# A change to a kernel

A Trainium2 kernel in Tile. Each change is traced through the code before it is run; then its result is given, and at the end why.

## The inputs

The reference program's inputs, by name, type and shape:

~~~text
L0_attn_x: float32 [8, 512, 128]
L0_attn_w_qkv: float32 [384, 128]
L0_attn_w_out: float32 [128, 128]
L0_ffn_w1_w: float32 [512, 128]
L0_ffn_w1_s: float32 [512]
L0_ffn_w2_w: float32 [512, 128]
L0_ffn_w2_s: float32 [512]
L0_ffn_h1_w: float32 [512, 512]
L0_ffn_h1_s: float32 [512]
L0_ffn_h2_w: float32 [512, 512]
L0_ffn_h2_s: float32 [512]
L0_ffn_w3_w: float32 [128, 512]
L0_ffn_w3_s: float32 [128]
L1_attn_Wq: float32 [128, 1024]
L1_attn_Wk: float32 [128, 1024]
L1_attn_Wv: float32 [128, 1024]
L1_attn_W_pre_th: float32 [16, 16]
L1_attn_W_post_th: float32 [16, 16]
L1_attn_mem_k: float32 [16, 4, 64]
L1_attn_mem_v: float32 [16, 4, 64]
L1_attn_head_scale_params: float32 [1, 16, 1, 1]
L1_attn_Wg: float32 [128, 1024]
L1_attn_bg: float32 [1024]
L1_attn_Wo: float32 [1024, 128]
L1_ffn_gate_w: float32 [16, 128]
L1_ffn_w1: float32 [16, 64, 128]
L1_ffn_w3: float32 [16, 64, 128]
L1_ffn_w2: float32 [16, 128, 64]
L1_ffn_sw1: float32 [64, 128]
L1_ffn_sw3: float32 [64, 128]
L1_ffn_sw2: float32 [128, 64]
~~~

## The kernel

This version passes the check below. Parts that the changes do not touch are left out, as marked.

~~~python
import math
from contextlib import ExitStack
import concourse.bass as bass
import concourse.tile as tile
from concourse import mybir
from concourse.bass import ds, ts
from concourse._compat import with_exitstack
F32 = mybir.dt.float32
F32R = mybir.dt.float32r
BF16 = mybir.dt.bfloat16
AF = mybir.ActivationFunctionType
ALU = mybir.AluOpType
AX = mybir.AxisListType
PSUM = bass.MemoryType.PSUM
P = 128
B, S, D = 8, 512, 128
NT = S // P
# ... lines 18 to 24 left out
H1, DH = 16, 64
NC = H1 * DH // P
NMEM = 4
TOPK = 64
QK_SCALE = 10.0
GI = P // H1
NG = P // GI
NE, EH = 16, 64
NEC = NE * EH // P
# ... lines 34 to 41 left out
    def pool(self, ctx, name, bufs=1, side="left", space=None):
# ... lines 43 to 61 left out
        for lo in range(0, n, 512):
# ... lines 63 to 70 left out
        for src, at in self.pieces(stage, name, shape):
# ... lines 72 to 74 left out
        hi = pool.tile(shape, F32R, tag=f"{name}_hi", name=f"{name}_hi")
        lo = pool.tile(shape, F32R, tag=f"{name}_lo", name=f"{name}_lo")
        for src, at in self.pieces(stage, name, shape):
# ... lines 78 to 92 left out
        hi = sb.tile([P, S], F32R, tag="xT_hi", name=f"xTh{name}")
        lo = sb.tile([P, S], F32R, tag="xT_lo", name=f"xTl{name}")
# ... lines 95 to 99 left out
        st = pool.tile([P, NT, 6], F32, tag="ln_st", name=f"ln_st{name}", bufs=2)
# ... lines 101 to 112 left out
class Rotary(Phase):
    def run(self, ctx, xa, then):
        tc, nc = self.tc, self.nc
        V, A, G = nc.vector, nc.scalar, nc.gpsimd
        wp = self.pool(ctx, "a0w")
        sb = self.pool(ctx, "a0", 2)
        ps = self.pool(ctx, "a0p", 2, space=PSUM)
# ... lines 120 to 173 left out
                    hi = sb.tile([P, S], F32R, tag="hi", name=f"{what}h{b}", bufs=1)
                    lo = sb.tile([P, S], F32R, tag="lo", name=f"{what}l{b}", bufs=1)
# ... lines 176 to 203 left out
        def maxima(b, m, r, a0):
# ... lines 205 to 208 left out
            if (r, a0) == (0, 0):
                live[b, m, "nm"] = sb.tile([P, NT, 4], F32, tag="nm", name=f"nm{b}_{m}")
            nm = live[b, m, "nm"]
# ... lines 212 to 234 left out
        def weights(b, h):
# ... lines 236 to 239 left out
            for tiles in ((0,), (1,), (2, 3)):
                p = ps.tile([P, S], F32, tag="st", name=f"st{b}_{h}_{tiles[0]}", bufs=3)
                lo = first[tiles[0]]
                hi = lo
                for t in tiles:
                    at, n = first[t] - lo, S - t * P
# ... lines 246 to 268 left out
        def divide(b, r):
# ... lines 270 to 275 left out
            rec = sb.tile([P, H0], F32, tag="rec", name=f"rec{b}_{r}")
# ... lines 277 to 333 left out
class FeedForward(Phase):
# ... lines 335 to 339 left out
        self.s3 = self.load(wp, "s3", [P, 1])
# ... lines 341 to 346 left out
    def run(self, ctx, side, xa, xs, then):
        nc = self.nc
        V, A, G = nc.vector, nc.scalar, nc.gpsimd
        sb = self.pool(ctx, "ff", 1, side)
        ps = self.pool(ctx, "ffp", 6, space=PSUM)
        ident, unroot, sc, s3 = self.ident, self.unroot, self.sc, self.s3
# ... lines 353 to 356 left out
        def halves(u, tag, name, hi=None):
# ... lines 358 to 384 left out
        def hidden(layer):
            def run(b):
                x, h = live[b]
                out = []
                for c in range(NHC):
# ... lines 390 to 399 left out
                    A.activation(u, p, AF.Gelu, scale=sc[:, 2 + layer, c : c + 1])
# ... lines 401 to 403 left out
        def output(b):
            x, h = live.pop(b)
# ... lines 406 to 409 left out
            A.mul(yT, p, s3)
# ... lines 411 to 417 left out
class Talking(Phase):
    def __init__(self, tc, a, ident, dram, xs, xo, flag):
# ... lines 420 to 425 left out
        self.v = each("tv", [P, NT, H1 * DH])
        self.vlast = each("tvl", [NMEM, H1 * DH])
        self.g = each("tg", [S, H1 * DH])
    def project_weights(self, ctx, side, stage):
        wp = self.pool(ctx, "tpw", side=side)
        self.w = [self.split(wp, stage, n, [P, H1 * DH]) for n in ("wq", "wvv", "wk", "wg")]
        self.gbias = self.load(wp, "bgrow", [P, H1 * DH])
        self.memk = self.load(wp, "memk", [NC * NMEM, 2, DH])
    def project(self, ctx, side):
        tc, nc = self.tc, self.nc
        sb = self.pool(ctx, "tp", 2, side)
        ps = self.pool(ctx, "tpp", 2, space=PSUM)
# ... lines 438 to 443 left out
        def norms(sq, parts, n, name):
            rn = sb.tile([P, n], F32, tag=f"rn{n}", name=f"rn{name}", bufs=3)[:parts]
            nc.vector.tensor_reduce(rn, sq, AX.X, ALU.add)
            nc.scalar.activation(rn, rn, AF.Sqrt)
            nc.vector.tensor_scalar_max(rn, rn, 1e-12)
            nc.vector.reciprocal(rn, rn)
            return rn.unsqueeze(2).to_broadcast([parts, n, DH])
# ... lines 451 to 460 left out
        nc.scalar.copy(memkT, pm)
        for t in xT:
            nc.vector.memset(t[:, :, :NMEM].bitcast(F32), 0.0)
        def fetch(b):
# ... lines 465 to 471 left out
            nc.scalar.copy(hi, flat)
            nc.vector.tensor_tensor(lo, flat, hi, ALU.subtract)
        def rows(b, lo, n, w, name):
            p = ps.tile([P, H1 * DH], F32, tag="mm", name=name, bufs=3)
            for half in range(2):
                self.product(
                    p[:n, ts(half, 512)],
                    [t[:, b, lo : lo + n] for t in xT],
                    [t[:, ts(half, 512)] for t in w],
                )
            return p
        def finish(b, t, what, u):
            n = f"{what}{b}_{t}"
            to = sb.tile([P, NC, P], F32, tag=f"{what}T", name=f"tp{n}")
            for half in range(2):
                pt = ps.tile([P, 4, P], F32, tag="t", name=f"pt{n}_{half}")
                for c in range(4):
                    nc.tensor.transpose(pt[:, c, :], u[:, ts(4 * half + c, P)], ident)
                if what == "k":
                    nc.scalar.copy(to[:, ts(half, 4), :], pt)
                else:
                    nc.scalar.copy(
                        to[:, ts(half, 4), :].rearrange("p k (a m c) -> p (k a) c m", a=4, c=4),
# ... lines 495 to 504 left out
        for b in range(B):
            if b + 1 < B:
                fetch(b + 1)
            for t in range(NT):
                for what, w in (("q", wq), ("v", wv), ("k", wk)):
                    n = f"{what}{b}_{t}"
                    if what == "v":
                        v = sb.tile([P, H1 * DH], F32, tag="v", name=f"tpv{b}_{t}")
                        p = rows(b, t * P, P, wv, f"p{n}")
                        nc.scalar.copy(v, p)
# ... lines 515 to 520 left out
                    p = rows(b, NMEM + t * P, P, w, f"p{n}")
                    sq = sb.tile([P, H1 * DH], F32, tag="sq", name=f"sq{n}")
                    nc.scalar.activation(sq, p, AF.Square)
                    rn = norms(sq.rearrange("p (h d) -> p h d", d=DH), P, H1, n)
                    u = sb.tile([P, H1, DH], F32, tag="u", name=f"u{n}", bufs=3)
                    nc.vector.tensor_mul(u, p.rearrange("p (h d) -> p h d", d=DH), rn)
                    wait.append((b, t, what, u.rearrange("p h d -> p (h d)")))
                    if len(wait) > 1:
                        finish(*wait.pop(0))
            v = sb.tile([NMEM, H1 * DH], F32, tag="vl", name=f"tpvl{b}", bufs=1)
            p = rows(b, S, NMEM, wv, f"pvl{b}")
            nc.vector.tensor_copy(v, p[:NMEM])
            nc.sync.dma_start(self.vlast[b], v)
        while wait:
            finish(*wait.pop(0))
        for b in range(B):
            for t in range(NT):
                p = rows(b, NMEM + t * P, P, wg, f"pg{b}_{t}")
                g = sb.tile([P, H1 * DH], F32, tag="g", name=f"tpg{b}_{t}", bufs=4)
# ... lines 540 to 542 left out
    def attend_weights(self, ctx, side):
# ... lines 544 to 547 left out
        postmix = self.load(wp, "postmix", [P, P])
        guess = self.load(wp, "guess", [P, 4, NT * NG])
        places = self.load(wp, "places", [P, WIN + 1])
        wo = self.load(wp, "wo", [P, NC, D])
        hscale = self.load(wp, "hscale", [P, NC])
        nc.vector.tensor_mul(wo, wo, hscale.unsqueeze(2).to_broadcast([P, NC, D]))
        last = wp.tile([NMEM, H1, NG // 4, GI], F32, tag="last", name="last")
        nc.vector.memset(last, 0.0)
        index = wp.tile([P, B * NT * NG], F32, tag="index", name="index")
        narrow = []
        for n, shape in (("rowof", [GI, P]), ("ahead", [GI, GI])):
            t = wp.tile(shape, BF16, tag=n, name=n)
            stage = index[:GI, : shape[1]]
# ... lines 561 to 563 left out
        nc.gpsimd.memset(index, 0.0)
        q = wp.tile([P, NC, 2, P], F32, tag="q", name="q")
        nc.gpsimd.memset(q, 0.0)
        roots = [self.constant(wp, "root", 0.5), self.constant(wp, "unroot", -0.5)]
        self.mixes = premix, postmix, guess, places, wo, last, narrow, q, index, roots
    def attend(self, ctx, side, then):
        tc, nc = self.tc, self.nc
        V, A, G = nc.vector, nc.scalar, nc.gpsimd
        premix, postmix, guess, places, wo, last, narrow, q, index, roots = self.mixes
        ident = self.ident
        (rowof, ahead), (root, unroot) = narrow, roots
        sb = self.pool(ctx, "ta", 1, side)
# ... lines 576 to 582 stand in the diff
        def width(r, i):
            return NMEM + r * P + GI * (i + 1)
        def parts(w):
            return [(0, w)] if w <= 512 else [(0, w // 2), (w // 2, w)]
        def side(r):
            return ("s", NMEM + 2 * P) if r < 2 else ("l", W)
        def needs(r, i):
            return r or i >= NG // 2
        def fetch_keys(b):
            keys[b] = kT = sb.tile([P, NC, W], F32, tag="kT", name=f"kT{b}")
            nc.sync.dma_start(kT, self.k[b])
        def fetch_values(b):
            v = sb.tile([P, NT, H1 * DH], F32, tag="v", name=f"v{b}")
            nc.sync.dma_start(v, self.v[b])
            vl = sb.tile([NMEM, H1 * DH], F32, tag="vl", name=f"vl{b}")
# ... lines 598 to 603 left out
        def products(b, r, h):
            if h == 0:
                tag, w = side(r)
                tiles[b, r, "d"] = sb.tile([P, H1, w], F32, tag=f"d{tag}", name=f"d{b}_{r}")
            d, kT = tiles[b, r, "d"], keys[b]
            for lo, hi in parts(NMEM + (r + 1) * P):
# ... lines 610 to 617 left out
                A.copy(d[:, h, lo:hi], p[:, : hi - lo])
        def turn(b, r, i):
            d = tiles[b, r, "d"]
            w = width(r, i)
            dg = sb.tile([P, W], F32, tag="dg", name=f"dg{b}_{r}_{i}", bufs=4)
            p0 = 32 * (i // 4) + i % 4
            nc.sync.dma_start(dg[:, :w], d[p0 : p0 + 4 * (GI - 1) + 1 : 4, :, :w])
            turned[b, r, i] = dg
        def block(g):
            n = f"_{g // BL}"
            st = {"x": [], "n": n}
# ... lines 629 to 635 stand in the diff
            b, r, i = seq[g]
            st, j = state[g // BL], g % BL
            dg = turned.pop((b, r, i))
            w = width(r, i)
            x = sb.tile([P, W], F32, tag="x", name=f"x{b}_{r}_{i}", bufs=NX)
            for k, (lo, hi) in enumerate(parts(w)):
                p = ps.tile([P, 512], F32, tag="px", name=f"px{b}_{r}_{i}_{lo}")
                n = hi - lo
                nc.tensor.matmul(p[:, :n], premix, dg[:, lo:hi], start=True, stop=(hi < w))
                if hi == w:
                    nc.tensor.matmul(p[:, n - GI : n], rowof, ahead, start=False, stop=True)
                to = st["mx"][:, j : j + 1]
                if k:
                    to = sm.tile([P, 1], F32, tag="mx1", name=f"mx1{b}_{r}_{i}")
                V.tensor_scalar(
                    x[:, lo:hi], p[:, :n], 1.0, None, ALU.mult, ALU.max, accum_out=to
                )
                if k:
                    m = st["mx"][:, j : j + 1]
                    V.tensor_tensor(m, m, to, ALU.max)
            if needs(r, i):
                bn = sm.tile([P, 6], F32, tag="bn", name=f"bn{b}_{r}_{i}", bufs=4)
                V.bn_stats(bn, x[:, : w - GI : BN])
                V.bn_aggr(st["mv"][:, j, :], bn)
            st["x"].append(x)
        def count(k, j, bias, to):
            b, r, i = seq[k * BL + j]
            w = width(r, i)
            dump = sb.tile([P, W], BF16, tag="dump", name=f"du{k}_{j}")
            x = state[k]["x"][j]
            A.activation(
                dump[:, :w], x[:, :w], AF.Sign, bias=bias[:, j : j + 1], accum_out=to[:, j : j + 1]
            )
        def search(k, j):
            b, r, i0 = seq[k * BL]
# ... lines 671 to 677 stand in the diff
            cols = slice(r * NG + i0, r * NG + i0 + BL)
            nz, gs, cw = (guess[:, k, cols] for k in range(3))
            if j == 0:
                sd, a1, nt, gap = (small(n) for n in ("sd", "a1", "nt", "gap"))
                V.tensor_scalar(sd, st["mv"][:, :, 1], 0.0, None, ALU.max)
                G.tensor_tensor(sd, sd, root.to_broadcast([P, BL]), ALU.pow)
                G.tensor_tensor(a1, sd, nz, ALU.mult)
                G.tensor_tensor(nt, a1, st["mv"][:, :, 0], ALU.subtract)
                G.tensor_tensor(gap, sd, gs, ALU.mult)
                st.update(nt=nt, gap=gap, s1=small("s1"), s2=small("s2"))
                for jj in range(BL):
                    count(k, jj, st["nt"], st["s1"])
            if j == 1:
                dd, u1, nt2 = small("dd", 2, BL), small("u1"), small("nt2")
                G.tensor_tensor(dd[:, 0], st["s1"], cw, ALU.add)
                G.tensor_tensor(u1, dd[:, 0], st["gap"], ALU.mult)
                G.tensor_tensor(nt2, st["nt"], u1, ALU.subtract)
                st.update(dd=dd, nt2=nt2)
                for jj in range(BL):
# ... lines 697 to 713 stand in the diff
            small = st["small"]
# ... lines 715 to 812 stand in the diff
                        h = 4 * a + c
                        nc.tensor.matmul(
                            p[ts(a, 32), c, :],
                            at[:, t, h, :, :].rearrange("p j m -> p (j m)"),
                            v[:, t, ts(h, DH)],
                            start=(t == 0),
                            stop=(t == r and not spill),
                        )
                if spill:
                    for a in range(4):
                        h = 4 * a + c
                        nc.tensor.matmul(
                            p[ts(a, 32), c, :],
                            last[:, h, :, :].rearrange("p j m -> p (j m)"),
                            v[:NMEM, r + 1, ts(h, DH)] if r + 1 < NT else vl[:, ts(h, DH)],
# ... lines 828 to 836 stand in the diff
                tiles[b, r, "o"] = sb.tile([P, 2, 4, P], F32, tag="o", name=f"o{b}_{r}")
            A.copy(
                tiles[b, r, "o"][:, :, :, ts(blk, 32)],
                p.rearrange("p c (a n) -> p c a n", a=4),
            )
            if spill:
                finish(b, r)
        def finish(b, r):
            o = tiles.pop((b, r, "o"))
            y = ps.tile([P, D], F32, tag="av", name=f"y{b}_{r}")
            for c in range(NC):
                nc.tensor.matmul(y, o[:, c % 2, c // 2, :], wo[:, c, :], start=(c == 0), stop=(c == NC - 1))
            x = sm.tile([P, D], F32, tag="res", name=f"res{b}_{r}", bufs=2)
            nc.sync.dma_start(x, self.xs[b][:, r, :])
            V.tensor_add(x, x, y)
            st = sm.tile([P, 6], F32, tag="lnst", name=f"lnst{b}_{r}")
            mv = sm.tile([P, 2], F32, tag="lnmv", name=f"lnmv{b}_{r}")
            V.bn_stats(st, x)
            V.bn_aggr(mv, st)
            V.tensor_scalar(mv[:, 1:2], mv[:, 1:2], EPS, None, ALU.add)
            G.tensor_tensor(mv[:, 1:2], mv[:, 1:2], unroot, ALU.pow)
            V.tensor_scalar(x, x, mv[:, 0:1], mv[:, 1:2], ALU.subtract, ALU.mult)
# ... lines 859 to 861 left out
        for h in range(H1):
            products(*order[0], h)
        fetch_rows(*order[1])
        for g in range(LEAD):
            turn(*seq[g])
        fetch_values(0)
        nblocks = len(seq) // BL
        for g in range(len(seq) + AT[-1] + BL):
            T, i = g // NG, g % NG
            if g < len(seq):
                if g % BL == 0:
                    block(g)
                if g + LEAD < len(seq):
                    turn(*seq[g + LEAD])
                mix(g)
            for at, stage in zip(AT, (search, choose, weigh)):
                k, j = (g - at) // BL, (g - at) % BL
                if 0 <= k < nblocks:
# ... lines 880 to 886 stand in the diff
                if i < H1 // 2:
                    products(*order[T + 1], 2 * i)
                    products(*order[T + 1], 2 * i + 1)
                elif i == H1 // 2 and T + 2 < len(order):
                    if order[T + 2][0] != order[T + 1][0]:
                        fetch_keys(order[T + 2][0])
                    ins = fetch_rows(*order[T + 2])
                    if T + 3 == len(order):
                        with tc.issue_after(ins.ins):
                            then(lambda n: sb.tile([P, W], F32, tag="y", name=n, bufs=3))
        far = sm.tile([P, 1], F32, tag="far", name="far", bufs=1)
        V.tensor_mul(index, index, index)
        V.tensor_reduce(far, index, AX.X, ALU.max)
        p = ps.tile([1, P], F32, tag="av", name="pfar")
        nc.tensor.transpose(p, far, ident)
        most = sm.tile([1, 1], F32, tag="most", name="most", bufs=1)
        V.tensor_reduce(most, p, AX.X, ALU.max)
# ... lines 904 to 910 stand in the diff
    def weights(self, stage):
        nc, wp = self.nc, self.wp
        self.identr = wp.tile([P, P], F32R, tag="identr", name="identr")
        nc.vector.tensor_copy(self.identr, self.ident)
        self.unroot = self.constant(wp, "unroot", -0.5)
        self.gw = self.load(wp, "gate", [P, NE])
        self.e1, self.e3 = (self.split(wp, stage, n, [P, NE * EH]) for n in ("e1", "e3"))
        self.s1, self.s3 = (self.split(wp, stage, n, [P, EH]) for n in ("s1", "s3e"))
    def run(self, ctx, side, xo, out):
        nc = self.nc
        V, A, G = nc.vector, nc.scalar, nc.gpsimd
        sb = self.pool(ctx, "ex", 2, side)
        ps = self.pool(ctx, "exp", 2, space=PSUM)
        ident, identr, unroot, gw = self.ident, self.identr, self.unroot, self.gw
        e1, e3, s1, s3 = self.e1, self.e3, self.s1, self.s3
# ... lines 926 to 932 left out
        for k in range(2):
            t = sb.tile([P, NT, 2, 32], F32R, tag=f"comb{k}", name=f"comb{k}", bufs=1)
            G.memset(t.bitcast(F32), 0.0)
            combs.append(t)
        live = {}
        def halves(u, parts, name):
# ... lines 939 to 941 left out
            G.tensor_tensor(lo, u, hi, ALU.subtract)
            return hi, lo
        def route(b):
# ... lines 945 to 951 left out
            A.copy(xT, pT)
# ... lines 953 to 955 left out
            G.tensor_tensor(lo, xT, hi, ALU.subtract)
# ... lines 957 to 960 left out
            nm = sb.tile([P, NT], F32, tag="nm", name=f"nm{b}")
            V.tensor_reduce(nm, p, AX.X, ALU.max, negate=True)
            e = sb.tile([P, NT, NE], F32, tag="e", name=f"e{b}")
            V.tensor_tensor(e, p, nm.unsqueeze(2).to_broadcast([P, NT, NE]), ALU.add)
            A.activation(e, e, AF.Exp)
# ... lines 966 to 968 left out
            total = sb.tile([P, NT], F32, tag="total", name=f"total{b}")
            V.tensor_reduce(total, e, AX.X, ALU.add)
            V.reciprocal(total, total)
            V.tensor_mul(pr[:, :, :NE], e, total.unsqueeze(2).to_broadcast([P, NT, NE]))
            yield
            best = sb.tile([P, NT, 8], F32, tag="best", name=f"best{b}")
            rest = sb.tile([P, NT, NE + 4], F32, tag="rest", name=f"rest{b}")
            for t in range(NT):
                V.max(best[:, t, :], pr[:, t, :])
            V.memset(best[:, :, 4:], -1.0)
            yield
            for t in range(NT):
                V.match_replace(rest[:, t, :], best[:, t, :], pr[:, t, :], -2.0)
            chosen = sb.tile([P, NT, NE], F32, tag="chosen", name=f"chosen{b}")
            V.scalar_tensor_tensor(
                chosen, rest[:, :, :NE], -1.5, pr[:, :, :NE], ALU.is_lt, ALU.mult
# ... lines 985 to 987 left out
            V.tensor_reduce(four, chosen, AX.X, ALU.add)
            V.reciprocal(four, four)
            V.tensor_mul(chosen, chosen, four.unsqueeze(2).to_broadcast([P, NT, NE]))
            comb = combs[b % 2]
            V.tensor_copy(comb[:, :, 0, :NE], chosen)
            V.tensor_tensor(comb[:, :, 1, :NE], chosen, comb[:, :, 0, :NE], ALU.subtract)
# ... lines 994 to 1000 left out
            A.copy(cT, pc)
            live[b] = x, (hi, lo), cT
            yield
        def act(b, c):
            _, xT, cT = live[b]
            n = P if c < NEC else EH
            w1, w3 = (e1, e3) if c < NEC else (s1, s3)
            at = ts(c, P) if c < NEC else slice(0, EH)
            p1 = ps.tile([P, S], F32, tag="mm", name=f"pe1_{b}_{c}", bufs=5)[:n]
            self.product(p1, [w[:, at] for w in w1], xT)
            p3 = ps.tile([P, S], F32, tag="mm", name=f"pe3_{b}_{c}", bufs=5)[:n]
            self.product(p3, [w[:, at] for w in w3], xT)
            u = sb.tile([P, S], F32, tag="u", name=f"u{b}_{c}", bufs=4)[:n]
            A.activation(u, p1, AF.Silu)
# ... lines 1015 to 1020 left out
        def output(b, c):
            a = live.pop((b, c))
# ... lines 1023 to 1027 left out
        def finish(b):
            yT = sb.tile([P, S], F32, tag="yT", name=f"yT{b}")
            A.copy(yT, live.pop((b, "y")))
# ... lines 1031 to 1033 left out
            x = live.pop(b)[0]
# ... lines 1035 to 1037 left out
        for _ in route(0):
            pass
        late = []
        for b in range(B):
            way = route(b + 1) if b + 1 < B else iter(())
            for c in range(NEC + 1):
                act(b, c)
                late.append((b, c))
                if len(late) > 2:
                    output(*late.pop(0))
# ... lines 1048 to 1053 left out
class AnyTalking:
# ... lines 1055 to 1066 left out
    def layernorm(self, pool, b):
        nc, x = self.nc, self.x
        st = pool.tile([P, NT, 6], F32, tag="ln_st", name=f"ln_st{b}", bufs=2)
# ... lines 1070 to 1075 left out
        nc.scalar.activation(rs, mv[:, :, 1], AF.Sqrt, bias=self.eps)
        nc.vector.reciprocal(rs, rs)
        for t in range(NT):
            nc.vector.tensor_scalar(
# ... lines 1080 to 1083 left out
                ALU.subtract,
                ALU.mult,
# ... lines 1086 to 1089 left out
        ps = psum.tile([P, 512], F32, tag=tag, name=f"xTp{b}_{tiles[0]}")
# ... lines 1091 to 1095 left out
    def run(self, ctx):
        tc, nc = self.tc, self.nc
        wp = ctx.enter_context(tc.tile_pool(name="a1w", bufs=1))
        sb = ctx.enter_context(tc.tile_pool(name="a1", bufs=2))
        ps = ctx.enter_context(tc.tile_pool(name="a1p", bufs=2, space=PSUM))
# ... lines 1101 to 1131 left out
        def prepare(b, t):
# ... lines 1133 to 1140 left out
            for what, w in (("q", wq), ("k", wk)):
                n = sb.tile([P, H1, DH], F32, tag=what, name=f"{what}{b}_{t}", bufs=1)
                for half in range(2):
                    p = ps.tile([P, 512], F32, tag="mm", name=f"p{what}{b}_{t}_{half}")
                    nc.tensor.matmul(p, xT, w[:, ts(half, 512)], start=True, stop=True)
                    nc.scalar.copy(
                        n[:, ts(half, 8), :], p.rearrange("p (h d) -> p h d", d=DH)
                    )
                normalized(sb, n, P, H1, f"{what}{b}_{t}")
                flat = n.rearrange("p h d -> p (h d)")
                for half in range(2):
                    p = ps.tile([P, 4, P], F32, tag="mm", name=f"p{what}T{b}_{t}_{half}")
                    for c in range(4):
                        nc.tensor.transpose(
                            p[:, c, :], flat[:, ts(4 * half + c, P)], self.ident
                        )
                    if what == "q":
                        nc.scalar.copy(qT[:, ts(half, 4), :], p)
                    else:
                        nc.scalar.copy(kT[:, ts(half, 4), NMEM + t * P : NMEM + (t + 1) * P], p)
            for half in range(2):
                p = ps.tile([P, 512], F32, tag="mm", name=f"pv{b}_{t}_{half}")
                nc.tensor.matmul(p, xT, wv[:, ts(half, 512)], start=True, stop=True)
                nc.scalar.copy(v[:, t, ts(half, 512)], p)
            g = sb.tile([P, NC, P], F32, tag="g", name=f"g{b}_{t}", bufs=2)
            for half in range(2):
                p = ps.tile([P, 4, P], F32, tag="mm", name=f"pg{b}_{t}_{half}")
                for c in range(4):
                    nc.tensor.matmul(
                        p[:, c, :], wg[:, ts(4 * half + c, P)], xT, start=True, stop=True
                    )
                for c in range(4):
                    cc = 4 * half + c
                    nc.scalar.activation(
                        g[:, cc, :], p[:, c, :], AF.Sigmoid, bias=gbias[:, cc : cc + 1]
                    )
            nc.gpsimd.tensor_mul(g, g, hscale.unsqueeze(2).to_broadcast([P, NC, P]))
            ready[b, t] = qT, g
        def dots(it):
# ... lines 1180 to 1185 left out
            qs = sb.tile([P, NC, GI, H1], F32, tag="qs", name=f"qs{b}_{r}_{i}", bufs=3)
            nc.gpsimd.tensor_mul(
                qs,
                qT[:, :, ts(i, GI)].unsqueeze(3).to_broadcast([P, NC, GI, H1]),
                pre.unsqueeze(2).to_broadcast([P, NC, GI, H1]),
# ... lines 1191 to 1204 left out
            nc.scalar.copy(x[:, :w], p[:, :w])
            diag = x[:, w - P : w]
            nc.gpsimd.tensor_add(diag, diag, later[:, ds(P - GI - GI * i, P)])
            live[it] = x
        def choose(it):
            b, r, i = it
            n = f"{b}_{r}_{i}"
            x = live.pop(it)
            w = NMEM + (r + 1) * P
            best = sb.tile([P, TOPK], F32, tag="best", name=f"best{n}")
            left = sb.tile([P, NMEM + S], F32, tag="left", name=f"left{n}", bufs=1)
            src = x
            for k in range(TOPK // 8):
                nc.vector.max(best[:, ts(k, 8)], src[:, :w])
                if k == 0:
                    nm = sb.tile([P, 1], F32, tag="nmax", name=f"nmax{n}")
                    nc.scalar.mul(nm, best[:, 0:1], -1.0)
                    e = sb.tile([P, NMEM + S], F32, tag="e", name=f"e{n}", bufs=1)
                    nc.scalar.activation(e[:, :w], x[:, :w], AF.Exp, bias=nm)
                if k < TOPK // 8 - 1:
                    nc.vector.match_replace(left[:, :w], best[:, ts(k, 8)], src[:, :w], -FMAX)
                    src = left
            em = sb.tile([P, NMEM + S], F32, tag="em", name=f"em{n}", bufs=3)
            total = sb.tile([P, 1], F32, tag="total", name=f"total{n}")
            nc.vector.scalar_tensor_tensor(
                em[:, :w],
                x[:, :w],
                best[:, TOPK - 1 : TOPK],
                e[:, :w],
                ALU.is_ge,
                ALU.mult,
                accum_out=total,
            )
            rec = sb.tile([P, 1], F32, tag="rtotal", name=f"rtotal{n}")
            nc.vector.reciprocal(rec, total)
            pn = sb.tile([P, P], F32, tag="pn", name=f"pn{n}", bufs=3)
            nc.scalar.activation(pn, post, AF.Copy, scale=rec)
            live[it] = em, pn
        def mix(it):
            b, r, i = it
            n = f"{b}_{r}_{i}"
            em, pn = live.pop(it)
            if i == 0:
                at = sb.tile([P, NG, NT, P], F32, tag="at", name=f"at{b}_{r}", bufs=1)
                atm = sb.tile([NMEM, NG, P], F32, tag="atm", name=f"atm{b}_{r}", bufs=1)
                live[b, r] = at, atm
            at, atm = live[b, r]
            p = ps.tile([P, NT, P], F32, tag="p", name=f"pp{n}")
            for t in range(r + 1):
                nc.tensor.matmul(
                    p[:, t, :], em[:, NMEM + t * P : NMEM + (t + 1) * P], pn, start=True, stop=True
                )
            nc.scalar.copy(at[:, i, : r + 1, :], p[:, : r + 1, :])
            if i % 4 == 0:
                live["m"] = ps.tile([NMEM, 4, P], F32, tag="mm", name=f"pm{n}")
            nc.tensor.matmul(live["m"][:, i % 4, :], em[:, :NMEM], pn, start=True, stop=True)
            if i % 4 == 3:
                nc.scalar.copy(atm[:, i - 3 : i + 1, :], live.pop("m"))
            if i == NG - 1:
# ... lines 1264 to 1269 left out
        def finish(b, r):
            at, atm = live.pop((b, r))
            _, g = ready.pop((b, r))
            v = keys[b][1]
            og = sb.tile([P, NC, P], F32, tag="tmp", name=f"og{b}_{r}", bufs=1)
            for half in range(2):
                p = ps.tile([P, 4, P], F32, tag="mm", name=f"po{b}_{r}_{half}")
                for c in range(4):
                    for j in range(2):
                        h = 2 * (4 * half + c) + j
                        o = p[ts(j, DH), c, :].rearrange("p (g i) -> p g i", i=GI)
                        for t in range(r + 1):
                            nc.tensor.matmul(
                                o, v[:, t, ts(h, DH)], at[:, :, t, ts(h, GI)], start=(t == 0), stop=False
                            )
                        nc.tensor.matmul(
                            o, memv[:, ts(h, DH)], atm[:, :, ts(h, GI)], start=False, stop=True
                        )
                nc.vector.tensor_mul(og[:, ts(half, 4), :], p, g[:, ts(half, 4), :])
            y = ps.tile([P, D], F32, tag="mm", name=f"y{b}_{r}")
            for c in range(NC):
                nc.tensor.matmul(
                    y, og[:, c, :], wo[:, c, :], start=(c == 0), stop=(c == NC - 1)
# ... lines 1293 to 1297 left out
        pipelined(
            [(b, r, i) for b in range(B) for r in range(NT) for i in range(NG)],
            [dots, choose, mix],
        )
WIN = 16
def norm_isf(p):
    lo, hi = -9.0, 9.0
    for _ in range(80):
# ... lines 1306 to 1311 left out
def guesses():
    import numpy as np
    aim = TOPK - WIN // 2
    out = np.zeros((P, 4, NT * NG), np.float32)
    for r in range(NT):
        for i in range(NG):
            w = NMEM + r * P + GI * (i + 1)
            for m in range(GI):
                n = w - GI + m + 1
                z = norm_isf(min(aim / n, 0.97))
                pdf = math.exp(-z * z / 2) / math.sqrt(2 * math.pi)
                rows = slice(m * H1, (m + 1) * H1)
                out[rows, :, r * NG + i] = (
# ... lines 1325 to 1331 stand in the diff
def two_layers(ctx: ExitStack, tc: tile.TileContext, a, out):
    nc = tc.nc
    dram = ctx.enter_context(tc.tile_pool(name="dram", bufs=1, space=bass.MemoryType.DRAM))
    xa, xs, xo = (
        [dram.tile([P, NT, D], F32, tag=f"{n}{b}", name=f"{n}{b}") for b in range(B)]
        for n in ("xa", "xs", "xo")
    )
    keep = ctx.enter_context(tc.tile_pool(name="two", bufs=1))
    flag = keep.tile([1, 1], mybir.dt.int32, tag="flag", name="flag")
# ... lines 1341 to 1377 left out
def laid_out(i):
# ... lines 1379 to 1381 left out
    def rows(w, n):
        return w.reshape(n, w.shape[0] // n, -1).transpose(1, 0, 2)
    x = i["L0_attn_x"].reshape(B * S, D)
    t["x"] = rows(x, B * NT)
# ... lines 1386 to 1397 left out
    for h in range(H0):
        for d in range(HD0):
            for what, part, at in ((0, 0, (0, 1)), (0, 1, (2,)), (1, 0, (0, 2)), (1, 1, (1,))):
                for n in at:
# ... lines 1402 to 1410 left out
    scale = f(1.0 / math.sqrt(HD0))
    for n, s in ((0, scale), (2, f(1.0))):
# ... lines 1413 to 1415 left out
    row, col = np.arange(P)[:, None], np.arange(P)[None, :]
    t["causal"] = np.where(col > row, f(-1e30), f(0.0)).astype(f)
    t["w1"], t["w2"] = i["L0_ffn_w1_w"].T, i["L0_ffn_w2_w"].T
    for n in ("h1", "h2", "w3"):
        w = rows(i[f"L0_ffn_{n}_w"].T, NHC)
# ... lines 1421 to 1425 left out
    t["s3"] = i["L0_ffn_w3_s"][:, None]
    for to, n in (("wq", "Wq"), ("wk", "Wk"), ("wvv", "Wv"), ("wg", "Wg")):
        t[to] = i[f"L1_attn_{n}"]
    t["wo"] = rows(i["L1_attn_Wo"], NC)
    t["bg"] = i["L1_attn_bg"].reshape(NC, P).T
    t["hscale"] = np.repeat(i["L1_attn_head_scale_params"].reshape(NC, 2).T, DH, 0)
    t["pre"] = np.repeat(i["L1_attn_W_pre_th"].T.reshape(NC, 2, H1).transpose(1, 0, 2), DH, 0)
    post = np.zeros((GI, H1, H1, GI), f)
    for n in range(GI):
        post[n, :, :, n] = i["L1_attn_W_post_th"].T
    t["post"] = post.reshape(P, P)
    off = np.arange(2 * P - GI)[None, :] - (P - GI)
    t["later"] = np.where(off > row // H1, f(-FMAX), f(0.0)).astype(f)
    t["memv"] = i["L1_attn_mem_v"].transpose(1, 0, 2).reshape(NMEM, H1 * DH)
    mk = i["L1_attn_mem_k"].reshape(NC, 2, NMEM, DH)
    t["memk"] = mk.transpose(0, 2, 1, 3).reshape(NC * NMEM, 2, DH)
    for to, n in (("premix", "pre"), ("postmix", "post")):
        mix = np.zeros((GI, H1, GI, H1) if to == "premix" else (GI, H1, H1, GI), f)
        for m in range(GI):
# ... lines 1445 to 1449 left out
    t["rowof"] = np.repeat(np.eye(GI, dtype=f), H1, 1)
    t["ahead"] = np.where(np.arange(GI)[None, :] > np.arange(GI)[:, None], f(-1e30), f(0.0))
    t["guess"] = guesses()
    t["places"] = np.repeat((np.arange(17, dtype=f) - 8)[None, :], P, 0)
# ... lines 1454 to 1457 left out
    t["e2"] = rows(i["L1_ffn_w2"].transpose(0, 2, 1).reshape(NE * EH, D), NEC)
# ... lines 1459 to 1480 left out
~~~

## The check

Each version is built for the chip and then run in the instruction-level simulator with its race detector on. The run must end, and the outputs must be finite and agree with the reference within bounds. A version can fail by a data race, a semaphore race, a deadlock, NaN or inf, wrong values, a read of memory that it has not written, or a refusal by the build. The simulator fills memory that was never written with NaN and refuses most reads of bytes that still belong to an earlier tile. Tile gives a tile its slot at its first write; tiles of one tag take their slots in the order in which the code first writes them, while other ready work may be reordered; a deadlock over slots is found when the kernel is built.

## Change 1, to the kernel above

~~~diff
--- before.py
+++ after.py
@@ -576,7 +576,7 @@
         sm = self.pool(ctx, "tas", 3, side)
         ps = self.pool(ctx, "tap", 2, space=PSUM)
         W = NMEM + S
-        BL = 4
+        BL, CB = 8, 4
         order = [(b, r) for b in range(B) for r in (0, 3, 1, 2)]
         seq = [(b, r, i) for b, r in order for i in range(NG)]
         keys, values, tiles, turned, state = {}, {}, {}, {}, {}
@@ -629,7 +629,7 @@
             def small(tag, *shape):
                 return sm.tile([P, *(shape or [BL])], F32, tag=tag, name=f"{tag}{n}")
             st["small"] = small
-            st["mx"] = sm.tile([P, BL], F32, tag="mx", name=f"mx{n}", bufs=5)
+            st["mx"] = sm.tile([P, BL], F32, tag="mx", name=f"mx{n}")
             st["mv"] = small("mv", BL, 2)
             state[g // BL] = st
         def mix(g):
@@ -671,7 +671,7 @@
             st = state[k]
             small = st["small"]
             if j == 0:
-                st["nm"] = sm.tile([P, BL], F32, tag="nm", name=f"nm{k}")
+                st["nm"] = small("nm")
                 G.tensor_scalar(st["nm"], st["mx"], -1.0, 0.0, ALU.mult, ALU.add)
             if not needs(r, i0):
                 return
@@ -697,17 +697,18 @@
                     count(k, jj, st["nt2"], st["s2"])
             if j == 2:
                 dd, ab = st["dd"], small("ab", 2, BL)
-                d2, f, u2, t3 = small("d2"), small("f"), small("u2"), small("t3")
+                d2, f, u2, t3, dm = (small(n) for n in ("d2", "f", "u2", "t3", "dm"))
                 G.tensor_tensor(d2, st["s2"], cw, ALU.add)
                 G.tensor_tensor(dd[:, 1], dd[:, 0], d2, ALU.subtract)
                 V.scalar_tensor_tensor(ab, dd, -1.0, dd, ALU.mult, ALU.max)
                 V.tensor_scalar(ab, ab, 2.0, None, ALU.add)
                 V.reciprocal(f, ab[:, 1])
-                V.tensor_tensor(f, f, ab[:, 0], ALU.mult)
+                G.tensor_tensor(f, f, ab[:, 0], ALU.mult)
                 V.scalar_tensor_tensor(u2, f, 0.75, d2, ALU.min, ALU.mult)
-                V.tensor_tensor(u2, u2, st["gap"], ALU.mult)
-                V.tensor_tensor(t3, st["nt2"], u2, ALU.subtract)
-                st["nt3"] = t3
+                G.tensor_tensor(u2, u2, st["gap"], ALU.mult)
+                G.tensor_tensor(t3, u2, st["nt2"], ALU.subtract)
+                G.tensor_tensor(dm, t3, st["mx"], ALU.subtract)
+                st.update(t3=t3, dm=dm)
         def choose(k, j):
             b, r, i0 = seq[k * BL]
             st = state[k]
@@ -715,98 +716,122 @@
             i = i0 + j
             w = width(r, i)
             x = st["x"][j][:, :w]
+            if j == 0:
+                st["total"], st["vk"] = small("total"), small("vk")
+            bias = st["nm"][:, j : j + 1]
             if not needs(r, i0):
-                if i == NG // 2 - 1:
-                    y = sb.tile([P, W], F32, tag="y", name=f"y{k}", bufs=3)[:, :w]
-                    V.tensor_scalar(y, x, -1.0, None, ALU.mult)
-                    best = sm.tile([P, 8], F32, tag="low", name=f"low{k}")
-                    V.max(best, y)
-                    st["vk"] = vk = small("vk")
-                    V.tensor_scalar(
-                        vk[:, j : j + 1], best[:, w - TOPK : w - TOPK + 1], -1.0, None, ALU.mult
-                    )
+                if i < NG // 2 - 1:
+                    A.activation(x, x, AF.Exp, bias=bias, accum_out=st["total"][:, j : j + 1])
+                    return
+                A.activation(x, x, AF.Exp, bias=bias)
+                y = sb.tile([P, W], F32, tag="y", name=f"y{k}", bufs=3)[:, :w]
+                V.tensor_scalar(y, x, -1.0, None, ALU.mult)
+                best = sm.tile([P, 8], F32, tag="low", name=f"low{k}", bufs=1)
+                V.max(best, y)
+                V.tensor_scalar(
+                    st["vk"][:, j : j + 1],
+                    best[:, w - TOPK : w - TOPK + 1],
+                    -1.0,
+                    None,
+                    ALU.mult,
+                )
                 return
             if j == 0:
                 st["best"], st["s3"] = small("best", BL, WIN + 1), small("s3")
-                G.tensor_scalar(st["best"][:, :, 0], st["nt3"], -1.0, 0.0, ALU.mult, ALU.add)
+                A.activation(st["best"][:, :, 0], st["dm"], AF.Exp)
             best, s3 = st["best"], st["s3"]
             y = sb.tile([P, W], F32, tag="y", name=f"y{k}_{j}", bufs=3)[:, :w]
             A.activation(
-                y, x, AF.Sign, bias=st["nt3"][:, j : j + 1], accum_out=s3[:, j : j + 1]
+                y,
+                x,
+                AF.Sign,
+                scale=-1.0,
+                bias=st["t3"][:, j : j + 1],
+                accum_out=s3[:, j : j + 1],
             )
-            G.tensor_scalar(y, y, 1.0, -(2.0**99), ALU.add, ALU.mult)
-            G.tensor_tensor(y, y, x, ALU.add)
+            A.activation(x, x, AF.Exp, bias=bias)
+            G.tensor_tensor(y, y, x, ALU.mult)
             V.max(best[:, j, 1:9], y)
-            V.match_replace(y, best[:, j, 1:9], y, -(2.0**100))
+            V.match_replace(y, best[:, j, 1:9], y, -2.0)
             V.max(best[:, j, 9:17], y)
-            if j < BL - 1:
+            if j % PB < PB - 1:
                 return
-            at = index[:, ts(k, BL)]
+            lo, hi = j + 1 - PB, j + 1
+            at = index[:, k * BL + lo : k * BL + hi]
+            col = r * NG + i0
             V.scalar_tensor_tensor(
-                at, s3, -0.5, guess[:, 3, r * NG + i0 : r * NG + i0 + BL], ALU.mult, ALU.add
+                at, s3[:, lo:hi], 0.5, guess[:, 3, col + lo : col + hi], ALU.mult, ALU.add
             )
-            tie = small("tie")
-            V.tensor_tensor(tie, best[:, :, 0], best[:, :, 1], ALU.is_equal)
-            V.scalar_tensor_tensor(at, tie, 100.0, at, ALU.mult, ALU.add)
-            one = small("one", BL, WIN + 1)
+            V.tensor_scalar(at, at, 1.5 * 2.0**23, None, ALU.add)
+            V.tensor_scalar(at, at, 1.5 * 2.0**23, None, ALU.subtract)
+            one = small("one", PB, WIN + 1)
             V.tensor_tensor(
                 one,
-                at.unsqueeze(2).to_broadcast([P, BL, WIN + 1]),
-                places.unsqueeze(1).to_broadcast([P, BL, WIN + 1]),
+                at.unsqueeze(2).to_broadcast([P, PB, WIN + 1]),
+                places.unsqueeze(1).to_broadcast([P, PB, WIN + 1]),
                 ALU.is_equal,
             )
-            G.tensor_tensor(one, one, best, ALU.mult)
-            st["vk"] = vk = small("vk")
-            V.tensor_reduce(vk, one, AX.X, ALU.add)
-            V.tensor_tensor(vk, vk, st["mx"], ALU.min)
+            G.tensor_tensor(one, one, best[:, lo:hi], ALU.mult)
+            V.tensor_reduce(st["vk"][:, lo:hi], one, AX.X, ALU.add)
         def weigh(k, j):
             b, r, i = seq[k * BL + j]
             st = state[k]
             n = f"{b}_{r}_{i}"
-            w = width(r, i)
             end = (r + 1) * P
-            if j == 0:
-                st["at"] = sb.tile([P, NT, H1, BL, GI], F32, tag="at", name=f"at{k}", bufs=2)
+            if j % 2 == 0:
+                total = st["total"]
+                for jj in (j, j + 1):
+                    if r or i + jj - j >= NG // 2 - 1:
+                        w = width(r, i + jj - j)
+                        e = st["x"][jj][:, :w]
+                        V.scalar_tensor_tensor(
+                            e,
+                            e,
+                            st["vk"][:, jj : jj + 1],
+                            e,
+                            ALU.is_ge,
+                            ALU.mult,
+                            accum_out=total[:, jj : jj + 1],
+                        )
+                V.reciprocal(total[:, j : j + 2], total[:, j : j + 2])
+            if j % CB == 0:
+                st["at"] = sb.tile([P, NT, H1, CB, GI], F32, tag="at", name=f"at{k}_{j}", bufs=2)
             at = st["at"]
-            x = st["x"][j][:, :w]
-            total = sm.tile([P, 1], F32, tag="total", name=f"total{n}", bufs=4)
-            bias = st["nm"][:, j : j + 1]
-            if r or i >= NG // 2 - 1:
-                e = sb.tile([P, W], F32, tag="e", name=f"e{n}", bufs=2)[:, :w]
-                A.activation(e, x, AF.Exp, bias=bias)
-                vk = st["vk"][:, j : j + 1]
-                V.scalar_tensor_tensor(x, x, vk, e, ALU.is_ge, ALU.mult, accum_out=total)
-            else:
-                A.activation(x, x, AF.Exp, bias=bias, accum_out=total)
-            e = st["x"][j]
+            e, w = st["x"][j], width(r, i)
             if w < end:
                 G.memset(e[:, w:end], 0.0)
-            rec = sm.tile([P, 1], F32, tag="rec", name=f"rec{n}", bufs=4)
-            V.reciprocal(rec, total)
             pn = sb.tile([P, P], F32, tag="pn", name=f"pn{n}", bufs=2)
-            G.tensor_scalar(pn, postmix, rec, 1.0, ALU.mult, ALU.mult)
+            G.tensor_scalar(pn, postmix, st["total"][:, j : j + 1], 1.0, ALU.mult, ALU.mult)
             p = ps.tile([P, NT, P], F32, tag="pa", name=f"pa{n}")
             for t in range(r + 1):
                 nc.tensor.matmul(p[:, t, :], e[:, ts(t, P)], pn, start=True, stop=True)
             A.copy(
-                at[:, : r + 1, :, j, :],
+                at[:, : r + 1, :, j % CB, :],
                 p[:, : r + 1, :].rearrange("p t (h m) -> p t h m", m=GI),
             )
             if i == NG - 1:
                 p = ps.tile([NMEM, P], F32, tag="av", name=f"pl{n}")
                 nc.tensor.matmul(p, e[:, end : end + NMEM], pn, start=True, stop=True)
-                A.copy(last[:, :, BL - 1, :], p.rearrange("p (h m) -> p h m", m=GI))
-        def collect(k):
-            b, r, i0 = seq[k * BL]
-            at = state.pop(k)["at"]
+                A.copy(last[:, :, CB - 1, :], p.rearrange("p (h m) -> p h m", m=GI))
+            if j % CB == CB - 1:
+                collect(k, j // CB)
+        def collect(k, half):
+            b, r, i0 = seq[k * BL + half * CB]
+            at = state[k]["at"]
+            if (half + 1) * CB == BL:
+                state.pop(k)
             v, vl = values[b]
-            blk = i0 // BL
-            spill = blk == NG // BL - 1
-            g = sb.tile([P, 4, DH], F32, tag="g", name=f"g{k}", bufs=2)
+            blk = i0 // CB
+            n = f"{b}_{r}_{blk}"
+            spill = blk == NG // CB - 1
+            g = sb.tile([P, 4, DH], F32, tag="g", name=f"g{n}", bufs=2)
             rows = self.g[b][r * P + 32 * blk : r * P + 32 * (blk + 1), :]
             for a in range(4):
-                nc.sync.dma_start(g[ts(a, 32)], rows[:, ts(a, 4 * DH)].rearrange("n (c d) -> n c d", d=DH))
-            p = ps.tile([P, 4, DH], F32, tag="av", name=f"po{k}")
+                nc.sync.dma_start(
+                    g[ts(a, 32)],
+                    rows[:, ts(a, 4 * DH)].rearrange("n (c d) -> n c d", d=DH),
+                )
+            p = ps.tile([P, 4, DH], F32, tag="av", name=f"po{n}")
             for c in range(4):
                 for t in range(r + 1):
                     for a in range(4):
@@ -828,9 +853,13 @@
                             start=False,
                             stop=True,
                         )
-            og = sb.tile([P, 2, P], F32, tag="og", name=f"og{k}", bufs=2)
-            V.tensor_mul(og.rearrange("p c d -> p (c d)"), p.rearrange("p c d -> p (c d)"), g.rearrange("p c d -> p (c d)"))
-            p = ps.tile([P, 2, P], F32, tag="av", name=f"pog{k}")
+            og = sb.tile([P, 2, P], F32, tag="og", name=f"og{n}", bufs=2)
+            V.tensor_mul(
+                og.rearrange("p c d -> p (c d)"),
+                p.rearrange("p c d -> p (c d)"),
+                g.rearrange("p c d -> p (c d)"),
+            )
+            p = ps.tile([P, 2, P], F32, tag="av", name=f"pog{n}")
             for c in range(2):
                 nc.tensor.transpose(p[:, c, :], og[:, c, :], ident)
             if blk == 0:
@@ -880,7 +909,6 @@
                     stage(k, j)
             k, j = (g - AT[-1]) // BL, (g - AT[-1]) % BL
             if 0 <= k < nblocks and j == BL - 1:
-                collect(k)
                 if k + 1 < nblocks and seq[(k + 1) * BL][0] != seq[k * BL][0]:
                     fetch_values(seq[(k + 1) * BL][0])
             if T + 1 < len(order):
@@ -904,7 +932,8 @@
         V.tensor_scalar(self.flag, most, (WIN / 2) ** 2 + 0.5, None, ALU.is_gt)
 NX, BN = 18, 2
 LEAD = 3
-AT = (5, 9, 13)
+PB = 4
+AT = (9, 13, 17)
 class Experts(Phase):
     def room(self, ctx, side):
         self.wp = self.pool(ctx, "exw", side=side)
@@ -1325,7 +1354,7 @@
                     -z,
                     0.5 / (n * pdf),
                     w - 2 * aim,
-                    TOPK - w / 2 - WIN / 2,
+                    TOPK - w / 2 - WIN / 2 - 0.25,
                 )
     return out
 @with_exitstack
~~~

### Trace

**Step 1. The hunks in order.**
- `BL` goes from 4 to 8 and `CB = 4` is new. `P=128`, `H1=16`, so `GI=8` and `NG=16`. `seq` holds 512 items and there are 64 blocks, two per (b, r).
- Tag `mx` drops from 5 buffers to the pool's 3, and `nm` comes from `small`.
- `search` j=2: four operations now run on G, there is a new tile `dm`, and `t3` has its sign flipped.
- `choose`: the exp is taken in place over x, candidates are exp values, `total` and `vk` are made at j=0, the select runs in groups of `PB`, index values are rounded, and tag `tie` goes.
- `weigh`: the mask runs on pairs, tags `e` and `rec` go, `at` is made per `CB`, and it calls `collect(k, half)`.
- `collect`: `blk` counts in `CB` units and names change. The main loop loses its `collect(k)`.
- `AT = (9, 13, 17)`, `PB = 4`, and `guess[3]` loses 0.25.

**Step 2. Are 18 `x` slots enough?** Item g is written in `mix(g)`. Its last readers are the matmuls of `weigh` at trip g+17. `mix(g+18)` comes one trip later, so it needs only releases from earlier code. Trip 18 reuses the slot of item 0, freed in trip 17. The last item, 511, is weighed at trip 528, inside `range(512+17+8)`. The fit is exact, with no wait on later code.

**Step 3. Stage order inside block k.** The x tiles are complete at trip 8k+7. `search` j=0,1,2 runs at 8k+9, +10, +11. `choose(k,j)` runs at 8k+13+j, so `t3`, `dm` and `nm` exist. With PB=4, `vk[0:4]` is written at 8k+16 and `vk[4:8]` at 8k+20. `weigh(k,0)` is at 8k+17 and `weigh(k,4)` at 8k+21. The pair read at j=2 needs `vk` 2 and 3, both present. At j=6 it needs x 7 already exponentiated, which happened at 8k+20, before 8k+23.

**Step 4. Small tags at three buffers.** `mx` is first written at 8k and last read by `dm` at 8k+11; its slot returns at 8k+24. `total` is first written at 8k+13 or 8k+17 and last read at 8k+24; block k+3 writes it at 8k+37 at the earliest. `best` and `s3` run from 8k+13 to 8k+20. `low` with one buffer is used once per b, within one `choose`. `one` is made twice per block under one name, `one_k`. Could that be refused? The passing code already has the name `nm0` both in `attend` and in `route`, in different pools, so a repeated name is tolerated at least there. No build refusal follows from the printed lines.

**Step 5. Non-needed block (r=0, i0=0).** `needs(0,i)` is false for i=0..7, exactly this block. Columns 0..6 of `total` come from the Exp's `accum_out`. For i=7, w=68: y = -exp, `V.max` gives the eight smallest, and `best[:, 4:5]` negated is the fifth smallest, hence the 64th largest. The row of query m has 7-m masked zeros. For m<3 the fifth smallest is 0, every entry passes `is_ge`, and masked ones add 0. In `weigh` j=6, `i + jj - j >= 7` selects only jj=7, whose `vk[:,7]` is written. Its `accum_out` writes `total[:,7]` before `V.reciprocal(total[:, 6:8])`. No unwritten column is read. `mv` is unread here because `search` returns.

**Step 6. The sign of the threshold.** `nt` is the negated threshold (Sign(x+nt)). The old `nt3 = nt2 - u2`; now `t3 = u2 - nt2`, the threshold itself. Sign(-x+t3) is +1 below and -1 above. `y*x` with x now exp gives +e below and -e above, so `V.max` yields the largest below. Values lie in [-1, 1], so the filler -2.0 lies outside them. Was x overwritten before Sign read it? Sign is traced first and Tile orders the write after the read.

**Step 7. The index.** With A above and B below, s3 = B-A = w-2A. Then `at` = w/2 - A + 64 - w/2 - 8 - 0.25 = 55.75 - A. Adding and subtracting 1.5·2^23 rounds this to 56-A, since spacing there is 1 and VectorE computes in fp32. `places` is -8..8, so the selected slot is 64-A: slot 0 is the threshold and slot n the n-th below. If one x equals the threshold, Sign gives 0 and s3 = w-1-2A, so `at` = 55.25-A and rounds to 55-A. For A=63 that is slot 0, the equal element, which is rank 64. For A=62 it is slot 1, also right. The equal element's y is 0, so it does not displace a positive candidate. The -0.25 therefore replaces the removed tie test.

**Step 8. Is slot 0 comparable with the exponentials?** `dm = t3 - mx` is rounded once, and ScalarE applies scale and bias as one fused multiply-add with one rounding, per the Trainium skill's ScalarE page. Both pass through Exp, so the same argument gives the same value. Two distinct x could collapse to one exp and admit a 65th entry. Gaps near rank 64 are far wider than fp32 spacing, so this is rare and small. When `at` leaves ±8, `vk` is 0, finite, and the flag test (`> 64.5` on the square) still fires. Could exp(dm) overflow and make 0·inf? The last step is `min(f, 0.75)*d2*gap`, a few deviations at most; exceeding 88 is implausible.

**Step 9. Index ranges.** `index[:, k*8+lo : k*8+hi]` ends at 512 for k=63, the tile's width. `guess` columns r*16+i0+8 reach 64.

**Step 10. `collect`.** `seq[k*8+half*4]` gives i0 = 0, 4, 8, 12 and `blk` 0..3; `spill` at 3. `at` keeps 4 query groups, so each lhsT slice is 32 columns wide. `last[:, :, 3, :]` matches shape `NG // 4`. `state.pop(k)` occurs only at half 1, after `at` is fetched. `fetch_values` for the next b follows the stage calls, so both halves have read `values[b]`. The av PSUM tag keeps its sequence pl, po, pog, y.

**Step 11. Zero fill.** For i=14, w=124 and columns 124..127 are memset. For i=15, w=132 and `e[:, 128:132]` is written. All matmul columns are written.

**Step 12. Engines and space.** The new G operations touch only SBUF tiles. PSUM tags keep shapes and counts. `e` frees 2·516·4 = 4128 bytes, while `best` adds about 816 and the other tags tens of bytes each. SBUF use falls.

**Step 13. Weighing.** The riskiest new access is the in-place Exp on x, whose tile is later masked and multiplied. It is closed by the trace order Sign, Exp, `G.tensor_tensor`, then `weigh` four trips later, and by NX=18 against a life of 18 trips. Residual risks are near ties in exp space and the repeated tile name. The forecast is a pass.

Verdict before the run: it passes the check (chance of passing: 84 in 100).

### Result

The version passed the check.

## Why change 1 passed

A near version read memory that it had not written, or went out of bounds:

~~~text
RuntimeError: Attempt to read data for sbuf tensor vk_1_11926 (id: 1349) accessed memory that's potentially conflicting with
  - ffx7_8137 (line 365, id: 814)
~~~

From that version to this one:

~~~diff
--- before.py
+++ after.py
@@ -755,21 +755,23 @@
             V.match_replace(y, best[:, j, 1:9], y, -2.0)
             V.max(best[:, j, 9:17], y)
-            if j < BL - 1:
+            if j % PB < PB - 1:
                 return
-            at = index[:, ts(k, BL)]
+            lo, hi = j + 1 - PB, j + 1
+            at = index[:, k * BL + lo : k * BL + hi]
+            col = r * NG + i0
             V.scalar_tensor_tensor(
-                at, s3, 0.5, guess[:, 3, r * NG + i0 : r * NG + i0 + BL], ALU.mult, ALU.add
+                at, s3[:, lo:hi], 0.5, guess[:, 3, col + lo : col + hi], ALU.mult, ALU.add
             )
             V.tensor_scalar(at, at, 1.5 * 2.0**23, None, ALU.add)
             V.tensor_scalar(at, at, 1.5 * 2.0**23, None, ALU.subtract)
-            one = small("one", BL, WIN + 1)
+            one = small("one", PB, WIN + 1)
             V.tensor_tensor(
                 one,
-                at.unsqueeze(2).to_broadcast([P, BL, WIN + 1]),
-                places.unsqueeze(1).to_broadcast([P, BL, WIN + 1]),
+                at.unsqueeze(2).to_broadcast([P, PB, WIN + 1]),
+                places.unsqueeze(1).to_broadcast([P, PB, WIN + 1]),
                 ALU.is_equal,
             )
-            G.tensor_tensor(one, one, best, ALU.mult)
-            V.tensor_reduce(st["vk"], one, AX.X, ALU.add)
+            G.tensor_tensor(one, one, best[:, lo:hi], ALU.mult)
+            V.tensor_reduce(st["vk"][:, lo:hi], one, AX.X, ALU.add)
         def weigh(k, j):
             b, r, i = seq[k * BL + j]
@@ -931,4 +933,5 @@
 NX, BN = 18, 2
 LEAD = 3
+PB = 4
 AT = (9, 13, 17)
 class Experts(Phase):
~~~

The easiest place to break is `vk`. `choose` makes the tile at j=0 and the masking in `weigh` reads it, and with `AT = (9, 13, 17)` weighing starts four trips after choosing starts. In block 1 (r=0, i0=8), `choose(1,j)` runs at trip 21+j and `weigh(1,j)` at 25+j.

`if j % PB < PB - 1:` with `PB = 4` lets the selection through at j=3 and j=7. `V.tensor_reduce(st["vk"][:, lo:hi], one, AX.X, ALU.add)` writes columns 0..3 at trip 24 and 4..7 at trip 28. The pairs read them at 25 and 27, then 29 and 31.

The near version had `if j < BL - 1:`. With `BL` at 8, the only write of `vk_1` came at trip 28, while `weigh(1,0)` read columns 0 and 1 at trip 25. The tile had no writer before that read, so its bytes could still be `ffx7`'s, as the message says. The reading instruction is likely the `is_ge` `V.scalar_tensor_tensor`; the message does not name it. `vk_0` escaped: its only column that is read, 7, is written at trip 20 and read at 23.

The deciding rules, that a slot comes at the first write and that most reads of an earlier tile's bytes are refused, come from the check's description. The trip numbers come from the code.

The trace in hindsight. Step 3 decided it: `vk[0:4]` at 8k+16 before 8k+17, `vk[4:8]` at 8k+20 before 8k+21. The recount agrees. Step 13 is false in "then `weigh` four trips later" for the masking of odd items: the pair loop masks item j+1 with item j, so an odd item is masked three trips after its Exp. It also ranks the in-place Exp as "The riskiest new access"; the near run failed at `vk`, which here has one trip to spare. The result settles step 4's doubt: two tiles named `one_k` per block are accepted. Step 8 rested on guesses ("far wider than fp32 spacing", "implausible"); the pass shows only that the test's inputs stay within bounds. Nothing was run on a chip.

To carry over. When a block size grows in a staged pipeline, recompute for each tile written once per block the trip of that write and the trip of the first read, because a write made only at the block's last j comes after a first read made at the reading stage's j=0 when the stage offset is less than `BL - 1` trips.
